# A change to a kernel

A Trainium2 kernel in Tile. Each change is traced through the code before it is run; then its result is given, and at the end why.

## The inputs

The reference program's inputs, by name, type and shape:

~~~text
x: float32 [4, 512, 512]
ctx_1024: float32 [4, 512, 256]
mask_BxS2_bf1: bool [4, 512]
L0_attn_Wq_w: float32 [512, 512]
L0_attn_Wq_b: float32 [512]
L0_attn_Wk_w: float32 [32, 512]
L0_attn_Wk_b: float32 [32]
L0_attn_Wv_w: float32 [32, 512]
L0_attn_Wv_b: float32 [32]
L0_xattn_Wq: float32 [128, 256]
L0_xattn_bq: float32 [128]
L0_xattn_Wk: float32 [128, 256]
L0_xattn_bk: float32 [128]
L0_ffn_gate_up_packed: int32 [2816, 64]
L0_ffn_gate_up_scales: float16 [4, 2816]
L0_ffn_down_packed: int32 [512, 176]
L0_ffn_down_scales: float16 [11, 512]
L1_attn_Wqkv_w: float32 [1536, 512]
L1_attn_Wqkv_b: float32 [1536]
L1_attn_out_w: float32 [512, 512]
L1_attn_out_b: float32 [512]
L1_xattn_Wq: float32 [512, 2048]
L1_xattn_Wk: float32 [256, 1024]
L1_xattn_Wv: float32 [256, 1024]
L1_xattn_Wo: float32 [2048, 512]
L1_ffn_Wr: float32 [32, 512]
L1_ffn_U: float32 [32, 512, 16]
L1_ffn_V: float32 [32, 16, 512]
L1_ffn_attr: float32 [32, 32]
L1_ffn_Wa: float32 [1, 32]
~~~

## The kernel

This version passes the check below. Parts that the changes do not touch are left out, as marked.

~~~python
import heapq
import math
from contextlib import ExitStack, nullcontext
import concourse.bass as bass
import concourse.tile as tile
from concourse import mybir
from concourse.masks import make_identity
from concourse._compat import with_exitstack
F32 = mybir.dt.float32
F32R = mybir.dt.float32r
F16 = mybir.dt.float16
BF16 = mybir.dt.bfloat16
# ... lines 13 to 18 left out
P = 128
NB = 4
S = 512
D = 512
QT = S // P
KC = D // P
NH = 16
HD = 32
# ... lines 27 to 29 left out
FI = 1408
NI = FI // P
XH = 128
# ... lines 33 to 38 left out
WBUFS = 11
START = 45.0
# ... lines 41 to 46 left out
BANKS = {"mm": 8}
Y = "mm", "mm", "mm", "mm"
TAGS = {"pj": "mm", "st": "mm", "sc": "mm", "acc": "mm"}
# ... lines 50 to 67 stand in the diff
DEBUG = None
W0, W1, WV, WO = 5.0, 0, 0, 0
ACT_EARLY = False
LEAD_FF = 8.0
M0 = 96
class View:
    def __init__(self, tile, ops=()):
        self.tile, self.ops = tile, ops
    def _op(name):
        return lambda self, *a, **k: View(self.tile, self.ops + ((name, a, k),))
# ... lines 78 to 80 left out
        got = self.tile.real()
# ... lines 82 to 85 left out
        got = self.tile.dtype
        for name, a, _ in self.ops:
            got = a[0] if name == "bitcast" else got
        return got
    def box(self):
        got = [(0, n) for n in self.tile.shape]
        for name, a, _ in self.ops:
            if name == "bitcast":
                continue
            if name == "__getitem__":
                for d, i in enumerate(a[0] if isinstance(a[0], tuple) else a):
                    if isinstance(i, slice):
                        lo, hi, _ = i.indices(self.tile.shape[d])
                    else:
                        lo, hi = i, i + 1
# ... lines 101 to 105 left out
        self.shape, self.dtype, self.make, self.key, self.cap = shape, dtype, make, key, cap
        self.got, self.seen, self.slot = None, [], None
# ... lines 108 to 111 left out
class Pool_:
    def __init__(self, pool, bufs, n):
        self.pool, self.bufs, self.n = pool, bufs, n
    def tile(self, shape, dtype, **k):
        tag = k.get("tag") or k["name"]
        def make(slot):
            where = {} if slot is None else {"tag": f"{tag}.{slot}", "bufs": 1}
            return self.pool.tile(list(shape), dtype, name=k["name"], **where)
        return View(Tile_(shape, dtype, make, (self.n, tag), k.get("bufs", self.bufs)))
class Task:
    def __init__(self, n, engine):
        self.n, self.engine, self.calls, self.preds, self.tiles = n, engine, [], {}, {}
        self.time = self.delay = self.columns = 0.0
class Recorder:
    def __init__(self):
# ... lines 127 to 138 stand in the diff
        if beside and last and last.engine == "tensor" and outs[0].tile in last.tiles:
            t = last
        else:
            t = Task(len(self.tasks), engine)
            self.tasks.append(t)
        t.calls.append((name, a, k))
        if engine == "tensor":
            n, (lo, hi) = width(outs[0]), ins[0].box()[0]
            if name == "transpose":
                n = n * (2 if ins[0].dtype() == F32 else 1)
            else:
                n = n * (4 if ins[0].dtype() == F32 else 1)
# ... lines 151 to 156 stand in the diff
                box, keep = v.box(), []
                assert w or v.tile.seen or v.tile.key[1] == "ident", (v.tile.key, name)
                for b, u, uw in v.tile.seen:
                    meet = all(p < r and q < s for (p, s), (q, r) in zip(b, box))
                    if meet and (w or uw) and u is not t:
                        t.preds[u] = True
                    inside = all(q <= p and s <= r for (p, s), (q, r) in zip(b, box))
                    if not (w and inside):
# ... lines 165 to 170 stand in the diff
    def __getattr__(self, name):
        return lambda *a, **k: self.rec.add(self.engine, name, a, k)
def width(v):
    n = 1
    for lo, hi in v.box()[1:]:
        n *= hi - lo
    return n
def cost(engine, name, outs, ins, k, nth):
    n = width((outs or ins)[0])
    narrow = any(v.dtype() in (U8, U16, F16, BF16) for v in (outs or ins)[:1])
    if engine == "sync" or name == "dma_start":
        lo, hi = (outs or ins)[0].box()[0]
        return 0.65, n * (hi - lo) * (2 if narrow else 4) / 360e3
    if engine == "tensor":
        f = ins[-1].dtype() == F32
        if name == "transpose":
            return n * (2 if f else 1) / 2400 + 0.0027, 0
        if nth > 1 or f:
            n = n / 2400 * (4 if f else 1)
            return n + 0.025 * nth + (nth - 1) // 4 * n, 0
        return n / 2400 * (1 if n >= 256 else 4) + 0.0027, 0
    if ins:
        n = min(n, width(ins[0])) if name in ("reciprocal", "transpose") else max(n, width(ins[0]))
    extra = sum(width(v) == 1 for v in ins[1:]) + (k.get('accum_out') is not None) * 0
    if engine == "gpsimd":
        if name == "memset":
            return 0.04 + n * 0.00083, 0
        return 0.95 if n < 64 else 0.17 + n * 0.00206, 0
    if engine == "scalar":
        accum = k.get("accum_out") is not None
        return 0.05 + n * 0.00083 + 0.093 * max(extra, accum) + 0.135 * accum, 0
    if name == "reciprocal":
        return 0.067 + n * 0.00625, 0
    if name in ("scalar_tensor_tensor", "tensor_scalar"):
        extra = 0.06 * extra
    else:
        extra = 0
    sb = all(v.tile.key[0] != "ps" for v in ins)
    if name in ("tensor_scalar", "tensor_copy") and sb or narrow:
        fast = narrow and name == "tensor_scalar"
        return 0.067 + extra + n * (0.00026 if fast else 0.00053), 0
    return 0.065 + extra + n * 0.00105, 0
LATENCY = {
    "tensor": {"vector": 0.2, "scalar": 0.2, "gpsimd": 0.23},
    "vector": {"vector": 0.13, "tensor": 0.22, "scalar": 0.17, "gpsimd": 0.16, "sync": 0.1},
    "scalar": {"scalar": 0.14, "tensor": 0.22, "vector": 0.13, "gpsimd": 0.17, "sync": 0.1},
    "gpsimd": {"gpsimd": 0.1, "tensor": 0.22, "vector": 0.07, "scalar": 0.08, "sync": 0.1},
# ... lines 218 to 223 stand in the diff
    for t in tasks:
        t.next = []
    for t in tasks:
        for p in t.preds:
            p.next.append(t)
    best = None
    for n in range(ROUNDS + 1):
        done = run(tasks, False)
# ... lines 232 to 238 stand in the diff
            break
# ... lines 240 to 247 stand in the diff
def run(tasks, back):
    for n, t in enumerate(tasks):
        t.n = n
        t.left = len(t.next if back else t.preds)
# ... lines 252 to 255 left out
    for t in tasks:
        for tile in t.tiles:
            if tile.cap:
                if not tile.users:
                    tile.end = 0.0
                    tag = tags.setdefault(
                        tile.key,
                        {"n": 0, "lo": 0, "got": set(), "free": [(0.0, i) for i in range(tile.cap)], "wait": []},
# ... lines 264 to 267 left out
    free = dict.fromkeys(("tensor", "vector", "scalar", "gpsimd", "sync"), 0.0 if back else 1.3)
    dma = {"free": 0.0, "ends": []}
    count = {}
    if not back:
        for n in range(WARM):
            k = int(free["tensor"] / TICK)
            count[k] = count.get(k, 0) + 4 * P
            free["tensor"] += 4 * P / 2400 * (1 if count.get(k - 1, 0) >= ENTRY else 2) + 0.0027
    future = {e: [] for e in free}
    ready = {e: [] for e in free}
    events, due = [], set()
    tiled = [False]
    def wake(t, e):
        ev = max(t, free[e]), e
        if ev not in due:
# ... lines 283 to 313 stand in the diff
                tile.live = True
                tile.slot = heapq.heappop(tag["free"])[1]
                tag["got"].add(tile.at)
                while tag["lo"] in tag["got"]:
                    tag["got"].remove(tag["lo"])
                    tag["lo"] += 1
                for e in tag["wait"]:
                    wake(now, e)
                tag["wait"] = []
        t.start = now
        t.end = now + t.time
        if t.engine == "tensor" and tiled[0] and not t.tiled:
# ... lines 326 to 328 left out
        if t.engine == "tensor" and not back:
            left, at = 1.0, now + t.end - t.start - t.time
            while left > 1e-9:
                k = int(at / TICK)
                time = t.time * (1 if count.get(k - 1, 0) >= ENTRY else 2)
# ... lines 334 to 338 left out
        free[t.engine] = t.end
# ... lines 340 to 345 left out
        for tile in t.tiles:
            if tile.cap:
                tile.users -= 1
                tile.end = max(tile.end, t.end)
                if not tile.users:
                    heapq.heappush(tile.tag["free"], (tile.end + SLOT, tile.slot))
                    for e in tile.tag["wait"]:
                        wake(tile.end + SLOT, e)
                    tile.tag["wait"] = []
# ... lines 355 to 359 left out
    for t in tasks:
        if not t.left:
            arm(t)
    done = []
    while events:
        now, e = heapq.heappop(events)
        due.remove((now, e))
        if now < free[e]:
            continue
        while future[e] and future[e][0][0] <= now:
            _, n, t = heapq.heappop(future[e])
            heapq.heappush(ready[e], (n, t))
# ... lines 372 to 385 stand in the diff
    assert len(done) == len(tasks), (len(done), len(tasks))
    return done
@with_exitstack
def decoder_kernel(ctx: ExitStack, tc: tile.TileContext, a: dict, out: bass.AP):
# ... lines 390 to 394 left out
    base = pool("base", None)
    small = pool("small", 4)
    wp = pool("weights", WBUFS)
    tp_ = pool("tiles", TBUFS)
    dram = pool("scratch", None, space=bass.MemoryType.DRAM)
    ps = pool("ps", 1, space=PSUM)
    x = base.tile([P, NB * QT, D], F32, name="x")
    for t in range(QT):
        nc.sync.dma_start(x[:, t, :], a["x"][0, t * P : (t + 1) * P, :])
    cols = base.tile([P, 19], F32, name="cols")
# ... lines 405 to 413 stand in the diff
    nc.vector.tensor_copy(identr, ident)
    ones = base.tile([P, HD], F32, name="ones")
    nc.gpsimd.memset(ones, 1.0)
    mhalf = base.tile([P, QT], F32, name="mhalf")
    nc.gpsimd.memset(mhalf, -0.5)
    shift = base.tile([P, 1], I32, name="shift")
    nc.gpsimd.iota(shift, pattern=[[0, 1]], base=0, channel_multiplier=1)
    nc.vector.tensor_scalar(shift, shift, 3, 2, ALU.bitwise_and, ALU.logical_shift_left)
    nc.vector.tensor_scalar(shift, shift, 12, None, ALU.bitwise_xor)
    desc_i = base.tile([P, NS], I32, name="desc_i")
    nc.gpsimd.iota(desc_i, pattern=[[-1, NS]], base=NS, channel_multiplier=0)
    desc = base.tile([P, NS], F32, name="desc")
# ... lines 426 to 434 left out
    def put(t0, t1, fns):
        for j, fn in enumerate(fns):
            clock["n"] += 1
            heapq.heappush(plan, (t0 + (t1 - t0) * (j + 0.5) / len(fns), clock["n"], fn))
    def after(dt, fn):
        put(clock["now"] + dt, clock["now"] + dt, [fn])
    def urgent(n):
        return tc.high_priority(n) if n else nullcontext()
    def f32(t):
        return t.bitcast(F32)
    def T(dt=F32, shape=(P, S), name="t"):
        return tp_.tile(list(shape), dt, tag="t", name=name)
    def pair(shape=(P, S), name="p"):
        return T(F32R, shape, name + "h"), T(F32R, shape, name + "l")
    def psum(tag):
        tag = TAGS.get(tag, tag)
        return ps.tile([P, S], F32, tag=tag, name=tag, bufs=BANKS[tag])
    def mm(dst, pairs, start=True, stop=True):
        for i, (l, r) in enumerate(pairs):
            nc.tensor.matmul(
                dst, lhsT=l, rhs=r, start=start and i == 0, stop=stop and i == len(pairs) - 1
            )
    def three(dst, pairs, start=True, stop=True):
        got = []
        for (lh, ll), (rh, rl) in pairs:
            got += [(lh, rh), (lh, rl), (ll, rh)]
# ... lines 461 to 472 stand in the diff
          with urgent(UL):
            if bias is None:
                nc.vector.tensor_tensor(lo, src, f32(hi), ALU.subtract)
            else:
                nc.vector.scalar_tensor_tensor(lo, src, bias, f32(hi), ALU.add, ALU.subtract)
        after(dt, high)
# ... lines 479 to 486 stand in the diff
        nc.vector.tensor_tensor(x[:, t, :], x[:, t, :], src, ALU.add)
    tok = lambda t: slice(t * P, (t + 1) * P)
    ALL = slice(None)
    stored, early = {}, []
    def split_weight(key, src, cols, keep=True, act=False):
        w = wp.tile([P, 2, S], F32R, tag="w", name="w")
        st = T(name="ws")
        nc.sync.dma_start(st if cols is None else st.rearrange("p (c o) -> p c o", c=cols), src)
        split_sbuf((w[:, 0, :], w[:, 1, :]), st, 3.5, act)
        if keep:
            stored[key] = dram.tile([P, 2, S], F32R, name=f"scr_{len(stored)}")
            after(8, lambda: nc.sync.dma_start(f32(stored[key]), f32(w)))
        return w
    def weight(t, key, src, cols=None, keep=False):
# ... lines 501 to 514 stand in the diff
        return w.rearrange("(c p) o -> p c o", p=P)
    def block_turn(tiles, got):
        tr, dr = [None] * 2, [None] * 2
        def turn(t):
            for j in range(2):
                if t == 0:
                    tr[j] = wp.tile([P, 2 * S], F32, tag="w", name="tr")
# ... lines 522 to 532 left out
        def back(k):
# ... lines 534 to 547 left out
    def layernorm_T(t0, t1, b, on_act=0, blocks=False):
        st = {"hT": [None] * KC, "h": [None] * QT}
        def stats(t):
            if t == 0:
                st["mv"] = small.tile([P, QT, 2], F32, name="mv")
            s6 = small.tile([P, 6], F32, name="s6")
            nc.vector.bn_stats(s6, x[:, b * QT + t, :])
            nc.vector.bn_aggr(st["mv"][:, t, :], s6)
        def rstd():
            var = small.tile([P, QT], F32, name="var")
            nc.vector.tensor_scalar(var, st["mv"][:, :, 1], LN_EPS, None, ALU.add)
            st["rstd"] = small.tile([P, QT], F32, name="rstd")
            inv_sqrt(st["rstd"], var)
            if on_act:
                st["nb"] = small.tile([P, QT], F32, name="nb")
                nc.vector.scalar_tensor_tensor(
                    st["nb"], st["mv"][:, :, 0], -1.0, st["rstd"], ALU.mult, ALU.mult
# ... lines 565 to 587 stand in the diff
                nc.tensor.transpose(tp[:, tok(t)], st["h"][t][:, c * P : (c + 1) * P], ident)
            st["hT"][c] = pair(name="hT")
            split(st["hT"][c], tp)
# ... lines 591 to 593 left out
        put(t0, m, [lambda t=t: stats(t) for t in range(QT)])
        put(m, m, [rstd])
# ... lines 596 to 614 left out
    def project(t0, t1, w, hT, n, done, tag="pj"):
        pieces(t0, t1, n, lambda k: (w(k), at(hT[k])), done, tag)
    def pieces(t0, t1, n, operands, done, tag="pj", wide=False):
        got = {}
# ... lines 619 to 629 left out
        got = [T(F32R, name="stack") for _ in range(HG)]
# ... lines 631 to 651 left out
    def group(t0, per, u, keys, values, done, on_dve, lead):
        def score(h, t):
            if h == 0 and t == 0:
                u["nm"] = small.tile([P, QT, HG], F32, name="nm")
            sc = psum("sc")
            nc.tensor.matmul(
                sc, lhsT=u["qs"][h][0:M0, tok(t)], rhs=keys(h)[0:M0, :], start=True, stop=True
# ... lines 659 to 663 left out
        def maxima():
# ... lines 665 to 668 left out
            def turn():
                tag = TAGS.get("pj", "pj")
                tp = ps.tile([P, S], F32R, tag=tag, name="pjm", bufs=BANKS[tag])
# ... lines 672 to 688 left out
        def exps(k, h):
            st = psum("st")
            nc.tensor.matmul(
                st,
                lhsT=keys(h)[0 : M0 + 2, tok(k)],
# ... lines 694 to 697 left out
            pT = u["pT"][k, h] = T(name="pT")
            def exp():
                with urgent(UE):
                    nc.scalar.activation(pT, st, AF.Exp, scale=1.0 / math.sqrt(HD))
            after(0.3, exp)
            def add():
# ... lines 704 to 711 stand in the diff
            if k == 0:
                u["po"] = psum("acc")
            for h in range(HG):
                nc.tensor.matmul(
                    u["po"][h * HD : (h + 1) * HD, :],
                    lhsT=values(h, k),
                    rhs=u["pT"][k, h],
                    start=(k == 0),
                    stop=(k == QT - 1),
# ... lines 721 to 727 stand in the diff
            for n, row in enumerate(rows):
                for h in range(HG):
                    nc.tensor.matmul(
                        pd[h * HD : (h + 1) * HD, :],
# ... lines 732 to 736 left out
            done(u["oT"], pd)
# ... lines 738 to 761 left out
    for b in range(NB):
# ... lines 763 to 777 left out
        def energies(t, u=u):
            sc = psum("sc")
            three(sc, [(at(u["qk"][0], ALL, tok(t)), at(u["qk"][1]))])
            nm = small.tile([P, 1], F32, name="nmx")
            e = u["at"][t] = T(name="at")
            den = small.tile([P, 1], F32, name="den")
            rec = small.tile([P, 1], F32, name="rec")
            after(
                0.5, lambda: nc.vector.tensor_reduce(nm, sc, AX.X, ALU.max, negate=True)
            )
            after(
# ... lines 789 to 795 stand in the diff
                nc.tensor.transpose(tp[:, tok(t)], u["at"][t][:, k * P : (k + 1) * P], ident)
            aT = wp.tile([P, 2, S], F32R, tag="w", name="aT")
            split((aT[:, 0, :], aT[:, 1, :]), tp)
            mixing[b, k] = dram.tile([P, 2, S], F32R, name=f"mix_{b}_{k}")
# ... lines 800 to 802 left out
    now = START
    per = PER_L0
    wq0 = [weight(-24 + c, ("q0", c), a["wq0"][c * P : (c + 1) * P, :]) for c in range(KC)]
    wkv = weight(-25, "kv0", chunks(a["wkv0"]), KC)
    for b in range(NB):
# ... lines 808 to 810 left out
        def turn_values(kv=kv):
            pv = psum("pj")[:, 0 : QT * HD].rearrange("p (k e) -> p k e", k=QT)
# ... lines 813 to 833 left out
        for c in range(KC):
# ... lines 835 to 840 left out
            project(
                t0 - A0 * per - W0,
                t0 - A0 * per + W0,
                lambda k, c=c: wq0[k](slice(c * P, (c + 1) * P)),
                hT,
                KC,
                queries,
            )
# ... lines 849 to 855 stand in the diff
                    pdn = psum("pj")[:, 0 : QT * HG].rearrange("p (t h) -> p t h", t=QT)
                    for t in range(QT):
                        nc.tensor.transpose(pdn[:, t, :], d4[0:HG, tok(t)], ident[0:HG, 0:HG])
                    after(0.5, lambda: nc.vector.reciprocal(rd, pdn))
                def weighted_back():
                    pon = psum("pj")
                    for t in range(QT):
                        nc.tensor.transpose(pon[:, tok(t)], oT[:, tok(t)], ident)
                    on = T(name="on")
                    def over():
                        nc.vector.tensor_tensor(
                            on.rearrange("p (g e) -> p g e", e=HD),
                            pon.rearrange("p (g e) -> p g e", e=HD),
                            rd.rearrange("p t h -> p (t h)")
                            .unsqueeze(2)
                            .to_broadcast([P, QT * HG, HD]),
                            ALU.mult,
# ... lines 873 to 880 stand in the diff
                after(4.5, sums_back)
                after(4.6, weighted_back)
            group(
                t0, per, u, lambda h, kv=kv: kv["ks"], lambda h, k, kv=kv: kv["v"][:, k, :], turn_back, ADD0, BL0
            )
    now += 16 * per
    def dequant(i):
        w = wp.tile([P, 4 * S], U16, tag="w", name="dw")
        nc.sync.dma_start(w, a["fp4"][i].rearrange("h k o -> h (k o)").unsqueeze(1).to_broadcast([HD, 4, 4 * S]))
        unpack(i, False, w[:, 0 : 2 * S], None)
        after(5, lambda: unpack(i, True, w[:, 2 * S : 3 * S], w[:, 3 * S : 4 * S].bitcast(F16)))
    def unpack(i, down, w, sc):
# ... lines 893 to 897 left out
        steps = [
# ... lines 899 to 902 left out
            lambda: dve.tensor_scalar(g, fb, 0.25, -0.25, ALU.min, ALU.add),
            lambda: dve.tensor_tensor(g, fb, g, ALU.add),
            lambda: dve.tensor_scalar(w, w, 0x8000, None, ALU.bitwise_and),
            lambda: dve.tensor_tensor(w, w, g.bitcast(U16), ALU.bitwise_or),
        ]
# ... lines 908 to 924 stand in the diff
    for b in range(NB):
        t0 = now + b * per
        aT = [None] * KC
        def load(k, aT=aT, b=b):
            w = wp.tile([P, 2, S], F32R, tag="w", name="aT")
            nc.sync.dma_start(f32(w), f32(mixing[b, k]))
            aT[k] = w[:, 0, :], w[:, 1, :]
        put(t0 - 0.9 * per, t0 - 0.3 * per, [lambda k=k, f=load: f(k) for k in range(KC)])
        hT = layernorm_T(t0 - 1.3 * per, t0 - 0.05 * per, b, NA["X0"])
        def mix(t, b=b, hT=hT, aT=aT):
            po = psum(("acc", "st")[t % 2])
            three(po, [(at(hT[c], ALL, tok(t)), at(aT[c])) for c in range(KC)])
# ... lines 937 to 949 stand in the diff
            sq = T(name="sq")
            nc.scalar.activation(sq, ys[t], AF.Square, accum_out=ss[:, t : t + 1])
        def root():
            ms = small.tile([P, QT], F32, name="ms")
            nc.vector.tensor_scalar(ms, ss, 1.0 / D, RMS_EPS / 256, ALU.mult, ALU.add)
            inv_sqrt(rr, ms)
        def add(t):
            xt = x[:, b * QT + t, :]
            nc.vector.scalar_tensor_tensor(xt, ys[t], rr[:, t : t + 1], xt, ALU.mult, ALU.add)
        for t in range(QT):
            after(1 + t, lambda t=t: square(t))
            after(8 + t, lambda t=t: add(t))
        after(6, root)
    ff0 = now
    for b in range(NB):
        per = PER_F1
# ... lines 966 to 972 stand in the diff
            def silu(pg, st=st):
                st["g"] = T(name="sg")
                nc.scalar.activation(st["g"], pg, AF.Silu, scale=4.0)
            def times(pu, st=st):
# ... lines 977 to 989 stand in the diff
                way = EVAC[c]
                if way == "A":
# ... lines 992 to 998 stand in the diff
                after(0.4, scaled)
                if c == KC - 1:
                    if EVAC.count("A") == 2:
# ... lines 1002 to 1008 stand in the diff
                t0,
# ... lines 1010 to 1023 stand in the diff
        put(t, t, [lambda i=i: dequant(i)])
    per = PER_L1
    now += GAP_L1
    bias_row = {}
    def load_bias():
        bias_row["t"] = T(name="outb")
        nc.sync.dma_start(bias_row["t"], a["outb"].to_broadcast([P, D]))
    put(now - 3.2 * per, now - 3.2 * per, [load_bias])
    for b in range(NB):
        tb = now + 4 * b * per - (A1 + 0.2) * per
# ... lines 1034 to 1040 stand in the diff
                tb + (0.9 + 0.1 * c) * per,
                ("v1", c),
                a["wqkv1"][c * P : (c + 1) * P, 2 * D : 3 * D],
                keep=True,
            )
            for c in range(KC)
        ]
# ... lines 1048 to 1054 stand in the diff
                tv - (WV if b else 0),
                tv + (WV if b else 0),
                KC,
                lambda c, k=k, hT=hT, wv=wv: (at(hT[c], ALL, tok(k)), wv[c]()),
                lambda pv, k=k, f=values: f(pv, k),
            )
        oT = []
        for c in range(KC):
            t0 = now + (4 * b + c) * per
            u = {}
            for j in range(2):
                n0 = j * D + c * P
# ... lines 1067 to 1091 left out
            def normalise(w, pd, c=c, oT=oT):
                rd = T(name="rdT")
                on = T(name="on")
# ... lines 1095 to 1118 left out
        for t in range(QT):
            to = te + 0.7 * per * (t + 0.5) / QT
            pieces(
# ... lines 1122 to 1125 left out
                lambda po, t=t, b=b: add_to_x(b * QT + t, po),
# ... lines 1127 to 1130 left out
    for b in range(NB):
# ... lines 1132 to 1141 left out
        for g in range(4):
# ... lines 1143 to 1170 left out
            def values(k, kv=kv, cT=cT, wv=wv, b=b):
                pv = psum("pj")[:, 0 : 2 * XH]
                three(
                    pv,
                    [
                        (at(cT[c], ALL, tok(k)), wv(slice(c * 2 * XH, (c + 1) * 2 * XH)))
                        for c in range(CC)
                    ],
                )
                if k % 2 == 0:
# ... lines 1181 to 1187 stand in the diff
            for i in range(4):
                h = 4 * g + i
                t0 = tg + i * per
                wq = weight(
# ... lines 1192 to 1194 left out
                    KC,
                    keep=True,
                )
                u = {"pe": [None] * QT, "pT": [None] * QT}
# ... lines 1199 to 1209 left out
                def score(t, u=u, kv=kv, i=i, mk=mk):
                    sc = psum("sc")
# ... lines 1212 to 1214 left out
                    nc.vector.tensor_tensor_reduce(
                        pe, sc, mk["b"], -1.0, 3e38, ALU.add, ALU.min, nm
                    )
                    nms = small.tile([P, 1], F32, name="nmsc", bufs=6)
                    nc.vector.tensor_scalar(nms, nm, 1.0 / math.sqrt(XH), None, ALU.mult)
                    den = small.tile([P, 1], F32, name="denc", bufs=6)
                    nc.scalar.activation(
                        pe, pe, AF.Exp, bias=nms, scale=-1.0 / math.sqrt(XH), accum_out=den
                    )
                    u["den", t] = den
                def scale(t, u=u):
# ... lines 1226 to 1232 stand in the diff
                        u["po"] = psum("acc")
                    n0 = (i // 2) * XH
                    three(
                        u["po"],
                        [(at(kv["v"][k // 2], ALL, k % 2, slice(n0, n0 + XH)), at(u["pT"][k]))],
# ... lines 1238 to 1240 left out
                    if k == QT - 1:
                        o = pair(name="o")
                        split(o, u["po"])
                        oT.append(o)
# ... lines 1245 to 1262 left out
            def project_out(t, b=b, oT=oT, wo=wo):
                po = psum("pj")
# ... lines 1265 to 1281 left out
        nc.scalar.activation(az, az, AF.Exp, scale=-1.0)
# ... lines 1283 to 1297 left out
    def wide(t1):
# ... lines 1299 to 1306 left out
    def reduced(src, op):
        dst = small.tile([P, QT], F32, tag="red", name="red", bufs=8)
# ... lines 1309 to 1314 left out
    for b in range(NB):
# ... lines 1316 to 1328 left out
        def gates(u=u):
# ... lines 1330 to 1332 left out
            sc = slots("scn")
# ... lines 1334 to 1366 left out
        def turn(c, u=u):
            tp = psum("st")
# ... lines 1369 to 1372 left out
        def outer(t, u=u, b=b):
            po = psum("pj")
            three(po, [(at(u["gT"][c], ALL, tok(t)), wrv[c]()) for c in range(KC)])
            res = T(name="res")
            nc.vector.scalar_tensor_tensor(
                res, po, u["gt"][:, t : t + 1], x[:, b * QT + t, :], ALU.mult, ALU.add
            )
            nc.sync.dma_start(out[b, t * P : (t + 1) * P, :], res)
# ... lines 1381 to 1383 left out
    first = {}
    for key, src, c in early:
# ... lines 1386 to 1396 left out
    done = arrange(nc.tasks)
# ... lines 1398 to 1407 left out
def _layout(i):
# ... lines 1409 to 1420 left out
    sc = i["L0_ffn_down_scales"].view(np.uint16)
    got = {
# ... lines 1423 to 1426 left out
        "cols": np.concatenate(
            [
                column(i["L0_attn_Wq_b"]),
                column(np.concatenate([kb, kb, kb, i["L0_attn_Wv_b"]])),
# ... lines 1431 to 1434 left out
            axis=1,
        ),
        "outb": i["L1_attn_out_b"][None],
        "wq0": i["L0_attn_Wq_w"].T,
# ... lines 1439 to 1445 stand in the diff
        "xwk1": i["L1_xattn_Wk"],
        "xwv1": i["L1_xattn_Wv"],
        "xwo1": i["L1_xattn_Wo"],
        "wr1": i["L1_ffn_Wr"].T,
        "wu1": i["L1_ffn_U"].transpose(1, 0, 2).reshape(D, NS * R),
        "wrv1": i["L1_ffn_V"].reshape(NS * R, D),
        "attr": np.concatenate([i["L1_ffn_attr"].reshape(-1), i["L1_ffn_Wa"].reshape(-1)])[None],
    }
    return {k: np.ascontiguousarray(v) for k, v in got.items()}
# ... lines 1455 to 1468 left out
~~~

## The check

Each version is built for the chip and then run in the instruction-level simulator with its race detector on. The run must end, and the outputs must be finite and agree with the reference within bounds. A version can fail by a data race, a semaphore race, a deadlock, NaN or inf, wrong values, a read of memory that it has not written, or a refusal by the build. The simulator fills memory that was never written with NaN and refuses most reads of bytes that still belong to an earlier tile. Tile gives a tile its slot at its first write; tiles of one tag take their slots in the order in which the code first writes them, while other ready work may be reordered; a deadlock over slots is found when the kernel is built.

## Change 1, to the kernel above

~~~diff
--- before.py
+++ after.py
@@ -50,18 +50,19 @@
 LN0, LN1 = 1.5, 1.5
 SUMS = 6.5
 WG = 1
-OUT1 = 2.4
+OUT1 = 3.0
 UM, UE, UH, UL = 0, 0, 0, 0
 ROUNDS = 4
 TRACE = []
 WARM = 24
 LOOK = {"tensor": 99999, "vector": 99999, "scalar": 99999, "gpsimd": 99999, "sync": 99999}
 T_X0, PER_A0 = 10.0, 60.0
-NA = {"L0": 0, "X0": 0, "FF": 0, "L1": 0, "X1": 0, "R1": 0}
+NA = {"L0": 4, "X0": 4, "FF": 0, "L1": 0, "X1": 0, "R1": 0}
 EARLY = "v1", "qk1", "o1"
 ACT_JIT = True
 EVAC = "AA01"
 DT = 6
+NT = 2
 VIA, DS = (0, 0, 1), 6
 DV = {"FF": (0, 1, 2, 3), "L1": (0, 1, 2, 3), "X1": (0, 1, 2, 3), "R1": (0, 1, 2)}
 PIN = "tensor", "vector", "scalar", "gpsimd", "sync"
@@ -127,12 +128,14 @@
         self.tasks = []
         for e in ("tensor", "vector", "scalar", "gpsimd", "sync"):
             setattr(self, e, RecordedEngine(self, e))
+    def either(self, *ways):
+        self.add(*ways[0])
+        t = self.tasks[-1]
+        for engine, name, a, k in ways[1 : FLEX]:
+            outs, ins = operands(name, a, k)
+            t.ways.append((engine, cost(engine, name, outs, ins, k, 1)[0], [(name, a, k)]))
     def add(self, engine, name, a, k):
-        outs = [v for v in (a[0], k.get("accum_out")) if isinstance(v, View)]
-        if name == "tensor_tensor_reduce":
-            outs.append(a[-1])
-        ins = [v for v in a[1:] + tuple(k.values()) if isinstance(v, View)]
-        ins = [v for v in ins if not any(v is o for o in outs)]
+        outs, ins = operands(name, a, k)
         q0, q1 = outs[0].box()[0] if outs else (0, 0)
         last = self.tasks[-1] if self.tasks else None
         beside = name == "matmul" and q1 - q0 == HD and ins[0].dtype() == F32
@@ -151,6 +154,7 @@
             t.columns += n * (hi - lo) / P
         t.tiled = engine == "tensor" and beside
         t.time, t.delay = cost(engine, name, outs, ins, k, len(t.calls))
+        t.ways = [(engine, t.time, t.calls)]
         for views, w in ((ins, False), (outs, True)):
             for v in views:
                 t.tiles[v.tile] = True
@@ -165,6 +169,12 @@
                         keep.append((b, u, uw))
                 keep.append((box, t, w))
                 v.tile.seen = keep
+def operands(name, a, k):
+    outs = [v for v in (a[0], k.get("accum_out")) if isinstance(v, View)]
+    if name == "tensor_tensor_reduce":
+        outs.append(a[-1])
+    ins = [v for v in a[1:] + tuple(k.values()) if isinstance(v, View)]
+    return outs, [v for v in ins if not any(v is o for o in outs)]
 class RecordedEngine:
     def __init__(self, rec, engine):
         self.rec, self.engine = rec, engine
@@ -218,6 +228,7 @@
     "sync": {"tensor": 0.1, "vector": 0.1, "scalar": 0.0, "gpsimd": 0.1},
 }
 SLOT = 0.25
+FLEX, LAZY = 9, 0.5
 TICK, ENTRY = 3.4134, 3060
 MODE = 0.087
 def arrange(tasks):
@@ -232,7 +243,7 @@
         span = max(t.end for t in done)
         TRACE.append(round(span, 1))
         if best is None or span < best[0]:
-            best = span, done, [(t.start, t.end) for t in done], [
+            best = span, done, [(t.start, t.end, t.engine, t.calls) for t in done], [
                 (tile, tile.slot) for t in done for tile in t.tiles
             ]
         if n == ROUNDS:
@@ -240,8 +251,8 @@
         tasks = sorted(done, key=lambda t: -t.end if t.engine != "sync" else -t.start - t.time)
         done = run(tasks, True)
         tasks = sorted(done, key=lambda t: -t.start - t.time)
-    for t, (t.start, t.end) in zip(best[1], best[2]):
-        pass
+    for t, was in zip(best[1], best[2]):
+        t.start, t.end, t.engine, t.calls = was
     for tile, slot in best[3]:
         tile.slot = slot
     return best[1]
@@ -283,31 +294,39 @@
             due.add(ev)
             heapq.heappush(events, ev)
     def arm(t):
-        est = 0.0
-        if back:
-            for p in t.next:
-                est = max(est, p.end + LATENCY[t.engine].get(p.engine, 0.0))
-            if t.engine == "sync":
-                est += 1.55 + t.delay
-        else:
-            for p in t.preds:
-                est = max(est, p.end + LATENCY[p.engine].get(t.engine, 0.0))
-        heapq.heappush(future[t.engine], (est, t.n, t))
-        wake(est, t.engine)
-    def room(t, now):
+        for engine, _, _ in t.ways:
+            est = 0.0
+            if back:
+                for p in t.next:
+                    est = max(est, p.end + LATENCY[engine].get(p.engine, 0.0))
+                if engine == "sync":
+                    est += 1.55 + t.delay
+            else:
+                for p in t.preds:
+                    est = max(est, p.end + LATENCY[p.engine].get(engine, 0.0))
+            heapq.heappush(future[engine], (est, t.n, t))
+            wake(est, engine)
+    def room(t, now, e):
+        first, time, _ = t.ways[0]
+        if e != first:
+            mine = next(w[1] for w in t.ways if w[0] == e)
+            if free[first] <= now or now + mine > free[first] + time * LAZY:
+                wake(max(now, free[first]) + 0.01, e)
+                return None
         for tile in t.tiles:
             if tile.cap and not tile.live:
                 tag = tile.tag
                 n = tile.at - tag["lo"] - sum(1 for g in tag["got"] if g < tile.at)
                 if len(tag["free"]) <= n:
-                    tag["wait"].append(t.engine)
+                    tag["wait"].append(e)
                     return None
                 at = tag["free"][0][0]
                 if at > now:
-                    wake(at, t.engine)
+                    wake(at, e)
                     return None
         return True
-    def take(t, now):
+    def take(t, now, e):
+        t.engine, t.time, t.calls = next(w for w in t.ways if w[0] == e)
         for tile in t.tiles:
             if tile.cap and not tile.live:
                 tag = tile.tag
@@ -372,14 +391,16 @@
         back_, got = [], None
         while ready[e]:
             n, t = heapq.heappop(ready[e])
-            if room(t, now):
+            if t.start is not None:
+                continue
+            if room(t, now, e):
                 got = t
                 break
             back_.append((n, t))
         for b in back_:
             heapq.heappush(ready[e], b)
         if got:
-            take(got, now)
+            take(got, now, e)
             done.append(got)
         elif future[e]:
             wake(future[e][0][0], e)
@@ -405,9 +426,9 @@
     nc.scalar.dma_start(cols, a["cols"])
     mask8 = base.tile([P, NB * QT], U8, name="mask8")
     nc.scalar.dma_start(mask8, a["mask_col"])
-    scales16 = base.tile([P, 2 * NI * KC], F16, name="scales16")
+    scales16 = base.tile([P, 2 * NI * KC + NI * NT], F16, name="scales16")
     nc.scalar.dma_start(scales16, a["gu_cols"])
-    scales = base.tile([P, 2 * NI * KC], F32, name="scales")
+    scales = base.tile([P, 2 * NI * KC + NI * NT], F32, name="scales")
     ident = base.tile([P, P], F32, name="ident")
     make_identity(real, ident.real())
     identr = base.tile([P, P], F32R, name="identr")
@@ -461,12 +482,23 @@
         mm(dst, got, start, stop)
     def at(pr, *ix):
         return pr[0][ix], pr[1][ix]
+    def copy(dst, src, *engines):
+        ways = {"scalar": "copy", "vector": "tensor_copy", "gpsimd": "tensor_copy"}
+        nc.either(*[(e, ways[e], (dst, src), {}) for e in engines])
+    def join(dst, l, r, op, *engines):
+        nc.either(*[(e, "tensor_tensor", (dst, l, r, op), {}) for e in engines])
+    def scaled_by(dst, src, s, *engines):
+        ways = {
+            "vector": ("vector", "tensor_scalar", (dst, src, s, None, ALU.mult), {}),
+            "scalar": ("scalar", "activation", (dst, src, AF.Copy), {"scale": s}),
+        }
+        nc.either(*[ways[e] for e in engines])
     def split(pr, src, bias=None, dt=0.3):
         hi, lo = pr
         def high():
           with urgent(UH):
             if bias is None:
-                nc.scalar.copy(hi, src)
+                copy(hi, src, "scalar", "vector")
             else:
                 nc.scalar.activation(hi, src, AF.Identity, bias=bias)
         def low():
@@ -479,8 +511,8 @@
         after(dt + 0.7, low)
     def split_sbuf(pr, src, dt, act=False):
         hi, lo = pr
-        after(dt, lambda: nc.scalar.copy(hi, src) if act else nc.vector.tensor_copy(hi, src))
-        after(dt + 0.8, lambda: nc.gpsimd.tensor_tensor(lo, src, f32(hi), ALU.subtract))
+        after(dt, lambda: copy(hi, src, *(("scalar", "vector") if act else ("vector", "scalar"))))
+        after(dt + 0.8, lambda: join(lo, src, f32(hi), ALU.subtract, "gpsimd", "vector"))
     def inv_sqrt(dst, src):
         nc.gpsimd.tensor_tensor(dst, src, mhalf, ALU.pow)
     def add_to_x(t, src):
@@ -501,14 +533,16 @@
         got = {}
         def load():
             if key in stored:
-                got["w"] = wp.tile([P, 2, S], F32R, tag="w", name="w")
+                got["w"] = wp.tile(stored[key].tile.shape, F32R, tag="w", name="w")
                 nc.sync.dma_start(f32(got["w"]), f32(stored[key]))
             else:
                 got["w"] = split_weight(key, src, cols, keep, act=ACT_JIT and keep)
         put(t, t, [load])
         if keep and key[0] in EARLY:
             early.append((key, src, cols))
-        def parts(sl=ALL):
+        def parts(sl=ALL, flat=False):
+            if flat:
+                return got["w"][:, sl]
             return got["w"][:, 0, sl], got["w"][:, 1, sl]
         return parts
     def chunks(w):
@@ -565,23 +599,13 @@
                 )
         def norm(t):
             h = st["h"][t] = T(name="h")
+            xt, rstd = x[:, b * QT + t, :], st["rstd"][:, t : t + 1]
+            mean = st["mv"][:, t, 0:1]
+            ways = [("vector", "tensor_scalar", (h, xt, mean, rstd, ALU.subtract, ALU.mult), {})]
             if t < on_act:
-                nc.scalar.activation(
-                    h,
-                    x[:, b * QT + t, :],
-                    AF.Identity,
-                    bias=st["nb"][:, t : t + 1],
-                    scale=st["rstd"][:, t : t + 1],
-                )
-                return
-            nc.vector.tensor_scalar(
-                h,
-                x[:, b * QT + t, :],
-                st["mv"][:, t, 0:1],
-                st["rstd"][:, t : t + 1],
-                ALU.subtract,
-                ALU.mult,
-            )
+                o = {"bias": st["nb"][:, t : t + 1], "scale": rstd}
+                ways.append(("scalar", "activation", (h, xt, AF.Identity), o))
+            nc.either(*ways)
         def turn(c):
             tp = psum("pj")
             for t in range(QT):
@@ -704,8 +728,8 @@
                 if k == 1:
                     u["acc"][h] = T(name="acc")
                 first = u["pT"][0, h] if k == 1 else u["acc"][h]
-                eng = nc.vector if k == QT - 1 and h < on_dve else nc.gpsimd
-                eng.tensor_tensor(u["acc"][h], first, pT, ALU.add)
+                order = ("vector", "gpsimd") if k == QT - 1 and h < on_dve else ("gpsimd", "vector")
+                join(u["acc"][h], first, pT, ALU.add, *order)
             if 0 < k < QT - 1 or k and on_dve >= 0:
                 after(1.0, add)
         def weigh(k):
@@ -721,7 +745,7 @@
                 )
             if k == QT - 1:
                 u["oT"] = T(name="oT")
-                after(0.9, lambda: nc.scalar.copy(u["oT"], u["po"]))
+                after(0.9, lambda: copy(u["oT"], u["po"], "scalar", "vector"))
         def sums():
             pd = psum("pj")
             rows = [u["acc"]] + [[u["pT"][QT - 1, h] for h in range(HG)]] * (on_dve < 0)
@@ -789,7 +813,7 @@
                 1.3, lambda: nc.scalar.activation(e, sc, AF.Exp, bias=nm, accum_out=den)
             )
             after(2.2, lambda: nc.vector.reciprocal(rec, den))
-            after(2.4, lambda: nc.vector.tensor_scalar(e, e, rec, None, ALU.mult))
+            after(2.4, lambda: scaled_by(e, e, rec, "vector", "scalar"))
         def turn(k, u=u, b=b):
             tp = psum("st")
             for t in range(QT):
@@ -849,7 +873,7 @@
             def turn_back(oT, pd, b=b, c=c):
                 dT = T(name="dT")
                 d4 = T(name="d4")
-                after(1.0, lambda: nc.scalar.copy(dT, pd))
+                after(1.0, lambda: copy(dT, pd, "scalar", "vector"))
                 after(1.6, lambda: nc.sync.dma_start(d4[0:HG, :], dT[0:P:HD, :]))
                 rd = small.tile([P, QT, HG], F32, name="rd")
                 def sums_back():
@@ -873,8 +897,8 @@
                         )
                     def add():
                         xc = x[:, b * QT : (b + 1) * QT, c * P : (c + 1) * P]
-                        nc.gpsimd.tensor_tensor(
-                            xc, xc, on.rearrange("p (t e) -> p t e", t=QT), ALU.add
+                        join(
+                            xc, xc, on.rearrange("p (t e) -> p t e", t=QT), ALU.add, "gpsimd", "vector"
                         )
                     after(0.8, over)
                     after(1.8, add)
@@ -908,17 +932,26 @@
         for k, step in enumerate(steps):
             after(5 + 0.9 * k, step)
         key = "dn" if down else "gu", i
-        stored[key] = dram.tile([P, 2, S], F32R, name=f"{key[0]}_{i}")
+        nt = NT * P if down else 0
+        wide = 2 * S - nt
+        stored[key] = dram.tile([P, wide], F32R, name=f"{key[0]}_{i}")
         r = {}
         def parts():
-            r["r"] = wp.tile([P, 2, S], F32R, tag="w", name="w")
+            r["r"] = wp.tile([P, wide], F32R, tag="w", name="w")
             if down:
                 v = T(name="dv")
-                dve.tensor_tensor(v, w.bitcast(BF16), sc, ALU.mult)
-                nc.scalar.copy(r["r"][:, 0, :], v)
-                nc.gpsimd.tensor_tensor(r["r"][:, 1, :], v, f32(r["r"])[:, 0, :], ALU.subtract)
+                hi, lo = r["r"][:, nt:S], r["r"][:, S:wide]
+                if nt < S:
+                    nc.vector.tensor_tensor(
+                        v[:, nt:S], w.bitcast(BF16)[:, nt:S], sc[:, nt:S], ALU.mult
+                    )
+                if nt:
+                    copy(r["r"][:, 0:nt], w.bitcast(BF16)[:, 0:nt], "scalar", "vector")
+                if nt < S:
+                    copy(hi, v[:, nt:S], "scalar", "vector")
+                    join(lo, v[:, nt:S], f32(hi), ALU.subtract, "gpsimd", "vector")
             else:
-                nc.scalar.copy(r["r"].rearrange("p j o -> p (j o)"), w.bitcast(BF16))
+                copy(r["r"], w.bitcast(BF16), "scalar", "vector")
         after(11, parts)
         after(13, lambda: nc.sync.dma_start(f32(stored[key]), f32(r["r"])))
     per = PER_X0
@@ -937,13 +970,20 @@
             after(2.4, lambda: add_to_x(b * QT + t, po))
         put(t0, t0 + per, [lambda t=t, f=mix: f(t) for t in range(QT)])
     now += NB * per + 2
-    def rms_add(b, y):
+    def rms_add(b, y, acc):
         ys = [T(name="y") for _ in range(QT)]
         for t in range(QT):
-            if t % 2:
-                nc.vector.tensor_copy(ys[t], y[t])
-            else:
-                nc.scalar.copy(ys[t], y[t])
+            order = ("vector", "scalar") if t % 2 else ("scalar", "vector")
+            if NT < KC:
+                copy(ys[t][:, NT * P : S], y[t], *order)
+            if NT and t % (KC // NT) == 0:
+                tp = psum("pj")
+            for c in range(NT):
+                n = (t % (KC // NT) * NT + c) * P
+                nc.tensor.transpose(tp[:, n : n + P], acc[c][:, tok(t)], ident)
+            if NT:
+                n = t % (KC // NT) * NT * P
+                copy(ys[t][:, 0 : NT * P], tp[:, n : n + NT * P], *order)
         ss = small.tile([P, QT], F32, name="ss")
         rr = small.tile([P, QT], F32, name="rr")
         def square(t):
@@ -966,7 +1006,7 @@
         tb = now
         now += NI * per + GAP_FF
         hT = layernorm_T(tb - 14, tb - 2, b, NA["FF"], b in DV["FF"])
-        y = {}
+        y, acc = {}, {}
         for i in range(NI):
             t0 = tb + i * per
             st = {}
@@ -977,13 +1017,13 @@
                 hm = T(name="hm")
                 nc.vector.tensor_tensor(hm, st["g"], pu, ALU.mult)
                 hs = st["hs"] = pair(name="hs")
-                after(1.0, lambda: nc.scalar.copy(hs[0], hm))
-                after(1.6, lambda: nc.gpsimd.tensor_tensor(hs[1], hm, f32(hs[0]), ALU.subtract))
+                after(1.0, lambda: copy(hs[0], hm, "scalar", "vector"))
+                after(1.6, lambda: join(hs[1], hm, f32(hs[0]), ALU.subtract, "gpsimd", "vector"))
             wgu = weight(t0 - LEAD_FF, ("gu", i), None)
             wd = weight(t0 + 1.6 * per - LEAD_FF, ("dn", i), None)
             def part(j, c, w=wgu, i=i, st=st, hT=hT, silu=silu, times=times):
                 p = psum(("sc", "pj")[c % 2])
-                vals = w(slice(c * P, (c + 1) * P))[j]
+                vals = w(slice(j * D + c * P, j * D + (c + 1) * P), True)
                 mm(p, [(vals, hT[c][0]), (vals, hT[c][1])])
                 n = (j * NI + i) * KC + c
                 s = scales[:, n : n + 1]
@@ -992,7 +1032,7 @@
                     st[j, c] = T(name="gu")
                 def scaled():
                     if way == "A":
-                        nc.scalar.activation(st[j, c], p, AF.Copy, scale=s)
+                        scaled_by(st[j, c], p, s, "scalar", "vector")
                     else:
                         to = st[j, int(way)]
                         nc.vector.scalar_tensor_tensor(to, p, s, to, ALU.mult, ALU.add)
@@ -1002,7 +1042,7 @@
                         one, two = (st[j, n] for n in range(KC) if EVAC[n] == "A")
                         after(
                             1.2,
-                            lambda: nc.gpsimd.tensor_tensor(one, one, two, ALU.add),
+                            lambda: join(one, one, two, ALU.add, "gpsimd", "vector"),
                         )
                     after(1.2, lambda: (silu, times)[j](st[j, 0]))
             put(
@@ -1010,14 +1050,32 @@
                 t0 + per,
                 [lambda j=j, c=c, f=part: f(j, c) for c in range(KC) for j in range(2)],
             )
-            def outer(t, i=i, st=st, w=wd, y=y):
-                if i == 0:
-                    y[t] = psum(Y[t])
-                three(y[t], [(at(st["hs"], ALL, tok(t)), w())], i == 0, i == NI - 1)
+            def outer(t, i=i, st=st, w=wd, y=y, acc=acc):
+                n = NT * P
+                if n < S:
+                    if i == 0:
+                        y[t] = psum(Y[t])[:, 0 : S - n]
+                    parts = w(slice(n, S), True), w(slice(S, 2 * S - n), True)
+                    three(y[t], [(at(st["hs"], ALL, tok(t)), parts)], i == 0, i == NI - 1)
+                if t < NT:
+                    p = psum("sc")
+                    vals = w(slice(t * P, (t + 1) * P), True)
+                    mm(p, [(vals, st["hs"][0]), (vals, st["hs"][1])])
+                    n = 2 * NI * KC + i * NT + t
+                    sc = scales[:, n : n + 1]
+                    def scaled():
+                        if i == 0:
+                            acc[t] = T(name="yT")
+                            scaled_by(acc[t], p, sc, "scalar", "vector")
+                        else:
+                            nc.vector.scalar_tensor_tensor(
+                                acc[t], p, sc, acc[t], ALU.mult, ALU.add
+                            )
+                    after(0.4, scaled)
             o = t0 + OUT1 * per
             put(o, o + per, [lambda t=t, f=outer: f(t) for t in range(QT)])
         f = tb + (NI + OUT1) * per + 0.1
-        put(f, f, [lambda b=b, y=y: rms_add(b, y)])
+        put(f + 1, f + 1, [lambda b=b, y=y, acc=acc: rms_add(b, y, acc)])
     ff_rest = ff0 + NI * per, now - 40
     for i in range(NI):
         t = DQ + (ff0 + NI * per - 45 - DQ) * i / NI
@@ -1034,7 +1092,7 @@
         hT = layernorm_T(tb - LN1 * per, tb, b, NA["L1"], b in DV["L1"])
         def add_bias(t, b=b):
             xt = x[:, b * QT + t, :]
-            nc.gpsimd.tensor_tensor(xt, xt, bias_row["t"], ALU.add)
+            join(xt, xt, bias_row["t"], ALU.add, "gpsimd", "vector")
         put(tb + 0.1 * per, tb + 2 * per, [lambda t=t, f=add_bias: f(t) for t in range(QT)])
         wv = [
             weight(
@@ -1048,7 +1106,7 @@
         v = {}
         def values(pv, k, v=v):
             v[k] = T(name="v")
-            nc.scalar.copy(v[k], pv)
+            copy(v[k], pv, "scalar", "vector")
         for k in range(QT):
             tv = tb + (1.35 + 0.65 * (k + 0.5) / QT) * per
             pieces(
@@ -1181,7 +1239,7 @@
                     kv["v"][k // 2] = pair((P, 2, 2 * XH), name="v")
                 vh, vl = at(kv["v"][k // 2], ALL, k % 2)
                 m = maskf[:, b * QT + k : b * QT + k + 1]
-                nc.scalar.activation(vh, pv, AF.Copy, scale=m)
+                scaled_by(vh, pv, m, "scalar", "vector")
                 nc.vector.scalar_tensor_tensor(vl, pv, m, f32(vh), ALU.mult, ALU.subtract)
             put(tg - 1.2 * per, tg + 0.2 * per, [lambda k=k, f=values: f(k) for k in range(QT)])
             oT = []
@@ -1226,7 +1284,7 @@
                     rec = small.tile([P, 1], F32, name="recc", bufs=6)
                     nc.vector.reciprocal(rec, u["den", t])
                     pe = u["pe"][t]
-                    nc.vector.tensor_scalar(pe, pe, rec, None, ALU.mult)
+                    scaled_by(pe, pe, rec, "vector", "scalar")
                 turns, aways, backs = block_turn(u["pe"], u["pT"])
                 def weigh(k, u=u, kv=kv, i=i, oT=oT):
                     if k == 0:
@@ -1439,7 +1497,13 @@
         "wkv0": np.concatenate([kw, kw, kw, i["L0_attn_Wv_w"].T], axis=1),
         "wx0": np.concatenate([i["L0_xattn_Wq"].T, i["L0_xattn_Wk"].T], axis=1),
         "fp4": np.concatenate([gu, dn, np.repeat(sc[:, None, None, :], HD, axis=1)], axis=2),
-        "gu_cols": i["L0_ffn_gate_up_scales"].reshape(KC, 2 * NI, P).transpose(2, 1, 0).reshape(P, -1),
+        "gu_cols": np.concatenate(
+            [
+                i["L0_ffn_gate_up_scales"].reshape(KC, 2 * NI, P).transpose(2, 1, 0).reshape(P, -1),
+                i["L0_ffn_down_scales"].reshape(NI, KC, P)[:, :NT].transpose(2, 0, 1).reshape(P, -1),
+            ],
+            axis=1,
+        ),
         "wqkv1": i["L1_attn_Wqkv_w"].T,
         "wout1": i["L1_attn_out_w"].T,
         "xwq1": i["L1_xattn_Wq"],
~~~

### Trace

1. The hunks in order.
 - Constants: `OUT1` 3.0, `NA` L0/X0 become 4, `NT = 2`.
 - `Recorder.either`, `operands`, `t.ways`: one task may run on alternative engines.
 - `arrange`/`run`/`arm`/`room`/`take`: the engine is chosen during scheduling and restored from the best round.
 - `scales16`, `scales`: 2·11·4 + 11·2 = 110 columns instead of 88.
 - `copy`, `join`, `scaled_by`: wrappers over `either`, used at splits, adds and evacuations.
 - `weight`: takes the stored shape and a `flat` slice.
 - `norm`: vector way, plus a scalar way reading `nb`.
 - Dequant: "dn" tiles become [128, 768], "gu" [128, 1024], tag "w".
 - `rms_add`, `outer`: output columns 0..255 are made transposed in `acc`, the rest in `y[t][:, 0:256]`.
 - `_layout`: `gu_cols` gains the down scales.

2. Scale columns. `n = 2 * NI * KC + i * NT + t` gives 88 for i=0,t=0, 98 for i=5,t=0 and 109 for i=10,t=1. The host array is `reshape(NI, KC, P)[:, :NT].transpose(2, 0, 1)`, so column i·2+t holds output channels t·128..t·128+127 of block i. The indices match the 110 columns. The conversion from `scales16` to `scales` is in left-out lines and cannot be read.

3. Does the value scaling agree? Silu uses `scale=4.0`, so gate and up carry 1/4; down weights carry another 1/4, giving 1/16 in y, which `RMS_EPS / 256` expects. The new path multiplies the undecorated `w` by the scale afterwards instead of before, so both halves of y carry the same factor.

4. Dequantised layout. For "dn", nt=256 and wide=768: [0:256] raw values, `hi` [256:512], `lo` [512:768]. `outer` reads `slice(n, S)` = 256:512 and `slice(S, 2*S-n)` = 512:768 for `three`, and t·128..t·128+127 for t=0,1. All 768 columns are written before the DMA to `stored[key]`. For "gu", j·512 + c·128 reaches 896:1024 at j=1,c=3. Consistent.

5. PSUM. `y[t]` keeps a bank of its own with 256 columns, 1 KiB. In `rms_add`, t=0 and t=2 open `tp`; n is 0,128 for t=0, 256,384 for t=1, then the same for t=2,3. Each copy takes n·: 0:256 or 256:512, matching. The transposes clear written-bits of that bank, but nothing there accumulates, so by the PSUM page of the Trainium skill the data survive. `acc[t]` is first written at i=0 and accumulated at i=1..10; `rms_add` comes after the last `scaled` in plan order, and its inputs are the same in every recording, so the recorder links them.

6. Operand legality of the alternatives. Every `join` that may use gpsimd has SBUF operands (`hm`, `one`, `x`, `pT`, `st`). PSUM sources go through scalar or vector only. GpSimd cannot touch PSUM, and no way asks it to.

7. Dependency recording under `either`. `self.add(*ways[0])` computes `t.preds` and `t.tiles` from the first way alone. For the other ways the code does `outs, ins = operands(name, a, k)` and uses them only inside `cost(...)`. Question: does any alternative read something the first way does not? `copy` and `join` pass identical operands. `scaled_by` has the same dst, src, s. `norm` differs: the vector way reads `xt, mean, rstd`; the scalar way reads `xt`, `rstd` and `st["nb"][:, t : t + 1]`.

8. Who writes `nb`? The single `nc.vector.scalar_tensor_tensor(st["nb"], st["mv"][:, :, 0], -1.0, st["rstd"], ...)` under `if on_act`. With `NA` 0 before, this line was not reached by the phases that used it; with 4 for L0 and X0 it is recorded. Its task has preds on `mv` and `rstd`, but no task names it as a pred, because no first way reads `nb`. So `t.next` of that task is empty.

9. What does scheduling make of it? In round 0 `rstd` ends on gpsimd at some time T. `LATENCY["gpsimd"]` gives vector T+0.07 for the `nb` write and scalar T+0.08 for `norm`. If vector is busy at T, the `nb` write sits in its queue. `room` admits the scalar way when `now + mine <= free[first] + time * LAZY`: mine is 0.05 + 512·0.00083 + 0.093·2 = 0.66; the vector time is 0.067 + 0.12 + 512·0.00053 = 0.46, half 0.23. So vector occupied about 0.43 further is enough, which is one 512-wide PSUM read at 0.065 + 512·0.00105 = 0.60. Then `take` moves `norm` to scalar, and `done` holds it before the `nb` write.

10. Later rounds. In the backward run a task without successors has `left` = 0 and est 0.0, so it starts near backward time zero; sorting by `-t.start - t.time` puts the `nb` writers near the end of the task order. In the next forward run they have the largest n, and vector takes them only when nothing else is ready. The condition that sends `norm` to scalar is that vector is busy, which is the same condition that holds back `nb`. There are 16 L0 and 16 X0 norms; the L0 call itself is left out, X0 prints `NA["X0"]`.

11. Emission. `arrange` returns the best round's order with `t.engine, t.calls = was`, and the calls are issued in that order. If the scalar activation precedes the `nb` write, the bias operand is a tile with no earlier write. Tile tracks dependencies from the issued order, so it cannot add an edge to a later write; it would see the write as following the read. The bytes are never-written memory, or an earlier tile's. The recorder's own `assert w or v.tile.seen` checks only first-way inputs at recording time, so nothing printed stops it.

12. Remaining places. `room`'s slot accounting also omits `nb` from the norm's `t.tiles`, so its slot is freed after its writer; with four slots the successors come much later, a lesser hazard. `if t.start is not None: continue` needs `start` reset per run; lines 252 to 255 are left out. Sliced views of a bitcast slice (`w.bitcast(BF16)[:, 0:nt]`) depend on the left-out tail of `box`; a whole-slice box would be conservative.

13. Weighing. The layout, scale and PSUM arithmetic of the transposed half holds. The fault is the missing edge from the `nb` writer to the scalar way of `norm`. It is not met on every schedule, but 32 norms and the low priority of the writer make it likely. The forecast is a read of an unwritten `nb` tile; if scheduling always happened to write `nb` first, the version would pass.

Verdict before the run: it reads memory that it has not written, or goes out of bounds (chance of passing: 24 in 100).

### Result

The version read memory that it had not written, or went out of bounds.

~~~text
RuntimeError: Attempt to read data for sbuf tensor nb_167 (id: 35) accessed memory that's uninitialized
~~~

## Trying a fix

Steps 7 to 11 found it: `nb_167` is an `nb` tile read by a scalar `norm` that was issued before its writer. `either` must record the operands of every way. Mending it there covers each helper; `copy`, `join` and `scaled_by` pass the same operands to all ways.

~~~diff
--- before.py
+++ after.py
@@ -134,4 +134,11 @@
         for engine, name, a, k in ways[1 : FLEX]:
             outs, ins = operands(name, a, k)
+            for v in [v for v in ins if v.tile not in t.tiles]:
+                t.tiles[v.tile] = True
+                box = v.box()
+                for b, u, uw in v.tile.seen:
+                    if uw and all(p < r and q < s for (p, s), (q, r) in zip(b, box)):
+                        t.preds[u] = True
+                v.tile.seen.append((box, t, False))
             t.ways.append((engine, cost(engine, name, outs, ins, k, 1)[0], [(name, a, k)]))
     def add(self, engine, name, a, k):
~~~

The `nb` writer becomes a predecessor of all four norms of its call, and the tile stays live until they end, so neither an early read nor an early reuse of its slot remains. Each `nb` now holds one of four slots about as long as `rstd` does. The schedule changes, so a slot deadlock or a fault later in the kernel, hidden by this early stop, could still show. Neither looks likely from the printed lines. Chance of passing: 77 in 100.

The patched version passed the check.

The run confirms that the patched version passes; it was not run on a chip. The patch cures the fault: the `nb` writer now precedes the read in the plan. It orders a little more than needed, since a `norm` planned on vector also waits for `nb`. No part of the change is given up. The filter `if v.tile not in t.tiles` would miss another region of a tile that the first way already touches; no printed way has one.

## Why change 1 failed

The recorder orders tasks only by the accesses it is told of, so each operand of every alternative way has to be recorded; the rule comes from the code. Before the change a task had one engine, and `add` recorded all that its call read. A chip would meet the same fault (not run): the activation would use whatever bytes lay in the slot as bias, because the write is issued after the read.

The trace in hindsight. The trace's forecast was right, and steps 7 and 8 decided it. Recounted, the figures of step 9 hold: scalar 0.66, vector 0.46, half of that 0.23, so vector must stay busy about 0.43 longer. The message settles the doubt whether a bad order is really chosen; which round or norm chose it is not shown. Step 10 goes too far where it starts the `nb` writer near backward time zero and gives it the largest `n`. The writer also touches its `mv` and `rstd` tiles, which have four slots per tag, and `room` holds it while four or more earlier tiles of a tag still lack a slot. If the left-out lines number the tiles in task order, the FF and L1 calls, four each, come before an X0 call in the backward run, so an X0 writer cannot start that early. The missing edge of steps 7 and 8 does not depend on this. Step 2's conversion of the scales, the L0 half of step 10, the issue order in step 11 and part of step 12 rest on left-out lines, and step 3 takes the 1/4 factors from printed constants, without the whole unpacking code. The second fault of step 12, the `nb` slot freed after its writer, is absent from the patched version, since the patch also adds the tile to `t.tiles`.

To carry over. When a scheduler gains alternative ways to run one task, check that dependencies and tile lifetimes are recorded for the operands of every way, especially one that reads a tile the first way does not.
